# A change to a kernel

A Trainium2 kernel in raw Bass. Each change is traced through the code before it is run; then its result is given, and at the end why.

## The inputs

From the reference program:

~~~python
kernel_name = 'mk_flamingo_gated_d1_seqx_r8_08fc00'
~~~

The reference program's inputs, by name, type and shape:

~~~text
x: float32 [64, 128, 128]
ctx_768: float32 [64, 77, 96]
g_xattn: float32 [1]
g_ffn: float32 [1]
L0_xattn_Wq: float32 [128, 128]
L0_xattn_bq: float32 [128]
L0_xattn_Wk: float32 [96, 128]
L0_xattn_bk: float32 [128]
L0_xattn_Wv: float32 [96, 128]
L0_xattn_bv: float32 [128]
L0_xattn_Wo: float32 [128, 128]
L0_xattn_bo: float32 [128]
L0_ffn_router_w: float32 [32, 128]
L0_ffn_router_bias: float32 [32]
L0_ffn_gate_w: float32 [32, 128, 128]
L0_ffn_up_w: float32 [32, 128, 128]
L0_ffn_down_w: float32 [32, 128, 128]
L0_ffn_sgate_w: float32 [512, 128]
L0_ffn_sup_w: float32 [512, 128]
L0_ffn_sdown_w: float32 [128, 512]
~~~

## The kernel

This version passes the check below. Parts that the changes do not touch are left out, as marked.

~~~python
from contextlib import ExitStack
import concourse.bass as bass
from concourse import mybir
F32 = mybir.dt.float32
BF16 = mybir.dt.bfloat16
U32 = mybir.dt.uint32
I32 = mybir.dt.int32
ALU = mybir.AluOpType
ACT = mybir.ActivationFunctionType
AX_X = mybir.AxisListType.X
B, T, D = 64, 128, 128
NKV, CKV = 77, 96
NH = 16
HD = D // NH
CLAMP = 10000.0
EPS = 1e-5
E, H = 32, 128
TOPK = 4
HS = 512
NS = HS // 128
TOKENS = B * T
CHUNKS = B // 4
EARLY = 2
ROW = D + 1
STRIDE = TOKENS + 128
DUMMY = E * STRIDE
XROWS = DUMMY + 128
TILES = 288
U3 = 8
X_PARTS = (2, 14, 16, 32)
TG = TILES // U3
TW = 2 * U3 + 2
PADS_SP = 20
NOWHERE = 1 << 20
C_ID, C_TRI, C_ONE, C_IOTA, C_EOFF, C_T, C_DEST, C_STEP, C_PADD, C_P, C_MASK, C_IND, C_TIND, C_END = (
    0, 128, 256, 384, 416, 448, 458, 462, 466, 467, 468, 472, 480, 488)
W_Q, W_O, W_R, W_SG, W_SU, W_SD, W_END = 0, 128, 256, 288, 800, 1312, 1824
V_RB, V_BO, V_BQ, V_GX, V_GF, V_END = 0, 32, 160, 161, 162, 163
GH = 4
NG = NH // GH
GK = GH * NKV
CH = GK // 128
TAIL = GK - 128 * CH
FILLS = NG * CH // 4 + 1
GC = GH * HD + GH
GS = 4 * GC
def build(nc, x, ctxT, wkv, wts, vecs, consts, gu, dn, out):
    x_rows = nc.dram_tensor("x_rows", (XROWS, ROW), F32).ap()
    y_rows = nc.dram_tensor("y_rows", (TOKENS * TOPK, D), F32).ap()
    tab_dram = nc.dram_tensor("tab_dram", (TG, TW), I32).ap()
    with ExitStack() as stack:
        def sb(name, shape, dt=F32):
            return stack.enter_context(nc.sbuf_tensor(name, shape, dt))
        def sem(name):
            return stack.enter_context(nc.semaphore(name))
        def sems(name, n=2):
            return [sem(f"{name}{i}") for i in range(n)]
        cst = sb("cst", [128, C_END])
# ... lines 59 to 61 left out
        w_gu = sb("w_gu", [128, E * 2 * H])
        w_dn = sb("w_dn", [128, E * D])
        x_all = sb("x_all", [128, B * D])
        x2T_all = sb("x2T_all", [128, TOKENS])
        x2T = sb("x2T", [128, T])
        gates = sb("gates", [128, B * TOPK])
        tg = sb("tg", [128, 2])
        eps = sb("eps", [128, 1])
        bq_s = sb("bq_s", [128, 1])
# ... lines 71 to 74 left out
        ident = cst[:, C_ID:C_ID + 128]
# ... lines 76 to 100 left out
        payload = sb("payload", [128, 2, TOPK, ROW])
# ... lines 102 to 107 left out
        e4 = sb("e4", [128, TOPK])
        se4 = sb("se4", [128, 1])
        rse4 = sb("rse4", [128, 1])
# ... lines 111 to 133 left out
        pad = sb("pad", [128, ROW])
        xin = sb("xin", [128, U3, ROW])
        xT = sb("xT", [128, 2, 128])
        sg = sb("sg", [128, 2, H])
        h = sb("h", [128, 2, H])
        hT = sb("hT", [128, 2, 128])
        y_sb = sb("y_sb", [128, U3, D])
        didx = sb("didx", [128, U3], U32)
        ssg = sb("ssg", [128, 2, 512])
        hs = sb("hs", [128, 2, 512])
        yld = w_gu[:, 0:8 * TOPK * D].rearrange("p (s q k d) -> p s q k d", s=2, q=4, k=TOPK)
        acc = w_gu[:, 8 * TOPK * D:8 * (TOPK + 2) * D].rearrange("p (s k q d) -> p s k q d", s=2, k=2, q=4)
        ps = stack.enter_context(nc.psum_tensor("ps", [128, 8, 512], F32))
        bank = [ps[:, i, :] for i in range(8)]
        ps_p, ps_o, ps_f, ps_b = bank[4:8]
        ov = ps[:, 5:7, :].rearrange("p b n -> p (b n)")[:, 0:NG * GS].rearrange("p (g c) -> p g c", c=GS)
        s_cst, s_w, s_vec, s_wkv, s_moe = sem("s_cst"), sem("s_w"), sem("s_vec"), sem("s_wkv"), sem("s_moe")
        s_x = sems("s_x", 4)
        s_zero, s_tg, s_eps, s_bq, s_b2g = (sem(n) for n in ("s_zero", "s_tg", "s_eps", "s_bq", "s_b2g"))
        s_tri, s_base0, s_dest0, s_pad = sem("s_tri"), sem("s_base0"), sem("s_dest0"), sem("s_pad")
# ... lines 154 to 158 left out
        S = {n: sem(n) for n in names.split()}
# ... lines 160 to 163 left out
        t_step, t_tab, t_store, t_load, t_padded, t_padded2, t_basei, t_padidx = (sem(n) for n in (
            "t_step", "t_tab", "t_store", "t_load", "t_padded", "t_padded2", "t_basei", "t_padidx"))
        xin_in, y_sent = sems("xin_in", U3), sems("y_sent", U3)
        xT_p, xT_d, gu_p, sg_d, h_d, hT_p, hT_d, dn_p, y_d, didx_d = (sems(n, 4) for n in (
            "xT_p", "xT_d", "gu_p", "sg_d", "h_d", "hT_p", "hT_d", "dn_p", "y_d", "didx_d"))
        yld_in, out_sent = sems("yld_in"), sems("out_sent")
        sg_p, ssg_d, hs_d, sy_p, take_d, acc_d = (sem(n) for n in ("sg_p", "ssg_d", "hs_d", "sy_p", "take_d", "acc_d"))
        def need(eng, s, count):
            if not isinstance(count, int) or count > 0:
                eng.wait_ge(s, count)
        passed = sem("passed")
        def need_first(eng, s, count):
            need(eng, s, count)
            if not isinstance(count, int):
                eng.sem_inc(passed, 1)
        def pipeline(eng, step):
            for i in range(-2, 4):
                step(i, i % 2, lambda k, i=i: 0 <= i + k < B)
            with eng.Fori(1, B // 4 - 1) as j:
                for u in range(4):
                    step(4 * j + u, u % 2, lambda k: True)
            for i in range(B - 4, B + 3):
                step(i, i % 2, lambda k, i=i: 0 <= i + k < B)
        def upto(m, u, each, slots=2):
            return each * ((m - u) // slots) if isinstance(m, int) else each // slots * (m - u)
        def counts(eng, j, last=0, dma=False):
            per_body, each = (1, 16) if dma else (U3 // 4, 1)
            return [each * (per_body * j + k) if isinstance(j, int) else eng.snap(each * (per_body * j + k))
                    for k in range(last + 1)]
        def tile_done(eng, places, n, u):
            need(eng, places[u % len(places)], n[u // len(places) + 1])
        def numbers(eng, numbers_sb, at, n, top):
            return nc.values_load_multi_w_load_instructions(
                numbers_sb[0:1, bass.ds(at, n)], engines=[eng.engine], min_val=0, max_val=top,
                skip_runtime_bounds_check_because="the table is computed within its bounds")[1]
        block = stack.enter_context(nc.Block())
        @block.sync
        def _(sp):
            xv = x.rearrange("b t d -> t b d")
            def load_x(q):
                first, n = sum(X_PARTS[:q]), X_PARTS[q]
                sp.dma_start(x_all[:, first * D:(first + n) * D].rearrange("p (b d) -> p b d", d=D),
                             xv[:, first:first + n, :]).then_inc(s_x[q], 16)
            def load_ctx(m, u):
                sp.dma_start(ctx_sb[:, u, :], ctxT[:, bass.ds(m * NKV, NKV)]).then_inc(ctx_in[u], 16)
            load_x(0)
            sp.dma_start(vec[:, :], vecs).then_inc(s_vec, 16)
            sp.dma_start(cst[:, :], consts).then_inc(s_cst, 16)
            sp.dma_start(wkv_sb[:, :], wkv).then_inc(s_wkv, 16)
            load_ctx(0, 0)
# ... lines 214 to 225 left out
            def step(i, u, has):
                if has(2) and not (isinstance(i, int) and i < 0):
                    need(sp, kv_p, i + 1)
                    load_ctx(i + 2, u)
                if isinstance(i, int) and i in later:
                    later[i]()
            pipeline(sp, step)
            sp.wait_ge(t_basei, 1)
            def paddings(e):
                for first in numbers(sp, basei, 4 * e, 4, XROWS - 128):
                    sp.dma_start(x_rows[bass.ds(first, 128), :], pad[:, :]).then_inc(t_padded, 16)
            with sp.Fori(0, 2) as e:
                paddings(e)
            sp.wait_ge(t_tab, 2)
            sp.dma_start(tab_dram, tab[0:TG, :]).then_inc(t_store, 16)
            with sp.Fori(2, PADS_SP // 4) as e:
                paddings(e)
# ... lines 243 to 248 left out
                sp.wait_ge(sent[u], 64 * (B // 2))
            def load_tiles(j):
                firsts = numbers(sp, tab_sb, j * TW, U3, XROWS - 128)
                n = counts(sp, j - 1, U3 // 4) if not isinstance(j, int) or j else [0] * U3
                for u in range(U3):
                    tile_done(sp, didx_d, n, u)
                    sp.dma_start(xin[:, u, :], x_rows[bass.ds(firsts[u], 128), :]).then_inc(xin_in[u], 16)
            load_tiles(0)
            with sp.Fori(1, TG) as j:
                load_tiles(j)
            for u in range(U3):
                sp.wait_ge(y_sent[u], 16 * TG)
            yv = y_rows.rearrange("(t p k) d -> p t (k d)", p=T, k=TOPK)
            outv = out.rearrange("b t d -> t b d")
            def load_y(c, v):
                need(sp, acc_d, 4 * TOPK * (c - 1))
                sp.dma_start(yld[:, v, :, :, :].rearrange("p q k d -> p q (k d)"),
                             yv[:, bass.ds(4 * c, 4), :]).then_inc(yld_in[v], 16)
            def store(c, v):
                need(sp, acc_d, 4 * TOPK * (c + 1))
                sp.dma_start(outv[:, bass.ds(4 * c, 4), :], acc[:, v, 0, :, :]).then_inc(out_sent[v], 16)
            for v in range(2):
                load_y(v, v)
            with sp.Fori(0, CHUNKS // 2 - 1) as j:
                for v in range(2):
                    store(2 * j + v, v)
                    load_y(2 * j + v + 2, v)
            for v in range(2):
                store(CHUNKS - 2 + v, v)
            for v in range(2):
                sp.wait_ge(out_sent[v], 16 * (CHUNKS // 2))
        @block.gpsimd
        def _(pool):
            pool.wait_ge(s_cst, 16)
            nc.gpsimd.tensor_copy(dest[:, 1, :], cst[:, C_DEST:C_DEST + TOPK]).then_inc(s_dest0, 1)
            nc.gpsimd.memset(pad[:, 0:D], 0.0).then_inc(s_pad, 1)
            pool.wait_ge(s_pad, 1)
            nc.gpsimd.tensor_copy(pad[:, D:ROW].bitcast(U32), cst[:, C_PADD:C_PADD + 1]).then_inc(s_pad, 2)
            pool.wait_ge(s_b2g, 1)
            pool.wait_ge(s_dest0, 1)
            def step(i, u, has):
                o = 1 - u
                if isinstance(i, int) and i in (-2, 0, 3):
                    for q in {-2: (0,), 0: (1,), 3: (2, 3)}[i]:
                        pool.wait_ge(s_x[q], 16)
                if has(0):
                    need_first(pool, xn_d, i + 1)
                    xi = x_all[:, bass.ds(i * D, D)]
                    nc.gpsimd.tensor_tensor(xi, xi, bias2[:, :], ALU.add).then_inc(xb_d, 1)
                if has(2):
                    m = i + 2
                    need(pool, rs1_d, m + 1)
                    need(pool, xnT_p, m - 1)
                    need_first(pool, xn_d, m)
                    nc.gpsimd.tensor_tensor(xc[:, :], x_all[:, bass.ds(m * D, D)],
                                            mv1[:, u, 0:1].broadcast_to([128, D]), ALU.subtract).then_inc(xc_d, 1)
                    need(pool, xc_d, m + 1)
                    nc.gpsimd.tensor_tensor(xn[:, u, :], xc[:, :], rs1[:, u:u + 1].broadcast_to([128, D]),
                                            ALU.mult).then_inc(xn_d, 1)
                if has(-3):
                    m, v = i - 3, o
                    need(pool, pos_d, m + 1)
                    nc.gpsimd.tensor_tensor(prod[:, :, :], onehot[:, :, :],
                                            pos[:, :].unsqueeze(1).broadcast_to([128, TOPK, E]),
                                            ALU.mult).then_inc(prod_d, 1)
                    need(pool, sent[v], upto(m, v, 64))
                    need_first(pool, dest_d, m)
                    nc.gpsimd.tensor_copy(payload[:, v, :, D:ROW].rearrange("p k o -> p (k o)").bitcast(U32),
                                          dest[:, 1 - v, :]).then_inc(pidx_d, 1)
                    need(pool, pidx_d, m + 1)
                    nc.gpsimd.tensor_tensor(dest[:, v, :], dest[:, 1 - v, :], cst[:, C_STEP:C_STEP + TOPK],
                                            ALU.add).then_inc(dest_d, 1)
                    need_first(pool, slot_d, m + 1)
                    for k in range(TOPK):
                        nc.gpsimd.indirect_dma_start(
                            x_rows, bass.IndirectOffsetOnAxis(ap=slot[:, v, k:k + 1], axis=0),
                            payload[:, v, k, :], None).then_inc(sent[v], 16)
            pipeline(pool, step)
            pool.wait_ge(t_padidx, 1)
            pool.wait_ge(s_pad, 3)
            for e in range(PADS_SP, E):
                nc.gpsimd.indirect_dma_start(x_rows, bass.IndirectOffsetOnAxis(ap=padidx[:, e:e + 1], axis=0),
                                             pad[:, :], None).then_inc(t_padded2, 16)
            def scatter(n, u):
                if u % 2 == 0:
                    need_first(pool, y_d[(u + 1) % 4], n[(u + 1) // 4 + 1])
                nc.gpsimd.indirect_dma_start(
                    y_rows, bass.IndirectOffsetOnAxis(ap=didx[:, u:u + 1], axis=0), y_sb[:, u, :], None,
                    bounds_check=TOKENS * TOPK - 1, oob_is_err=False).then_inc(y_sent[u], 16)
            with pool.Fori(0, TG) as j:
                n = counts(pool, j, U3 // 4)
                for u in range(U3):
                    scatter(n, u)
        @block.scalar
        def _(act):
            act.wait_ge(s_vec, 16)
            nc.scalar.activation(tg[:, :], vec[:, V_GX:V_GF + 1], ACT.Tanh).then_inc(s_tg, 1)
            nc.scalar.mul(bq_s[:, :], vec[:, V_BQ:V_BQ + 1], HD ** -0.5).then_inc(s_bq, 1)
            nc.scalar.preload_act_table_set("natural_log_exp_and_others")
# ... lines 348 to 350 left out
            def step(i, u, has):
                o = 1 - u
                def relu(n):
                    p = prob[:, u, 2 * n:2 * n + 2, :]
                    need(act, diff_d, 2 * i + n + 1)
                    nc.scalar.activation(p, p, ACT.Relu, scale=-1.0).then_inc(relu_d, 1)
                def exp(n):
                    need(act, relu_d, 2 * i + n + 1)
                    p = prob[:, u, 2 * n:2 * n + 2, 0:128 * CH]
                    nc.scalar.activation(p, p, ACT.Exp, scale=-1.0).then_inc(exp_d, 1)
                def exp_tails():
                    need(act, relu_d, 2 * i)
                    nc.scalar.activation(ptail[:, o, :, 0:TAIL], prob[:, o, :, 128 * CH:GK], ACT.Exp,
                                         scale=-1.0).then_inc(exp_d, 1)
                def fill(f):
                    n = 4 if f < FILLS - 1 else NG // 2
                    need(act, pt_p, FILLS * (i - 1) + f + 1)
                    need(act, pv_p, FILLS * (i - 2) + f + 1)
                    nc.scalar.copy(pT[:, f, 0:n, :].rearrange("p a b -> p (a b)"), ps_p[:, 0:n * T]).then_inc(pt_d, 1)
# ... lines 370 to 429 left out
                if has(-2):
                    need(act, x2T_p, i - 1)
                    need(act, lg_p, i - 2)
                    nc.scalar.copy(x2T[:, :], ps_b[:, 0:T]).then_inc(x2T_d, 1)
                    nc.scalar.copy(x2T_all[:, bass.ds((i - 2) * T, T)], ps_b[:, 0:T]).then_inc(x2Ta_d, 1)
                if has(0):
                    exp(1)
            pipeline(act, step)
            nc.scalar.preload_act_table(ACT.Silu)
            def ssilu(n, u):
                need(act, sg_p, 2 * n + 1)
                need(act, hs_d, n - 1)
                nc.scalar.activation(ssg[:, u % 2, :], bank[u % 2][:, :], ACT.Silu).then_inc(ssg_d, 1)
            for n in range(4 * EARLY):
                ssilu(n, n % 4)
            def evac(n, u):
                tile_done(act, xT_p, n, u)
                nc.scalar.copy(xT[:, u % 2, :], bank[u % 2][:, 0:128]).then_inc(xT_d[u % 4], 1)
            def silu(n, u):
                tile_done(act, gu_p, n, u)
                nc.scalar.activation(sg[:, u % 2, :], bank[2 + u % 2][:, 0:H], ACT.Silu).then_inc(sg_d[u % 4], 1)
            def h_turned(n, u):
                tile_done(act, hT_p, n, u)
                nc.scalar.copy(hT[:, u % 2, :], bank[4 + u % 2][:, 0:128]).then_inc(hT_d[u % 4], 1)
            def body(j, first=False, last=False):
                n = counts(act, j, U3 // 4 + 1)
                for u in range(U3):
                    silu(n, u)
                    if not (first and u == 0):
                        h_turned(n, u - 1)
                    if not (last and u >= U3 - 2):
                        evac(n, u + 2)
            for u in range(2):
                evac(counts(act, 0, 1), u)
            body(0, first=True)
            with act.Fori(1, TG - 1) as j:
                body(j)
            body(TG - 1, last=True)
            h_turned(counts(act, TG - 1, U3 // 4), U3 - 1)
            with act.Fori(EARLY, CHUNKS) as j:
                for u in range(4):
                    ssilu(4 * j + u, u)
        @block.vector
        def _(dve):
# ... lines 474 to 478 left out
            dve.wait_ge(s_cst, 16)
            nc.vector.tensor_copy(tri[:, :], cst[:, C_TRI:C_TRI + 128]).then_inc(s_tri, 1)
            nc.vector.tensor_copy(ones[:, :], cst[:, C_ONE:C_ONE + 128]).then_inc(s_tri, 1)
            nc.vector.tensor_copy(base[:, 0, :], cst[:, C_EOFF:C_EOFF + E]).then_inc(s_base0, 1)
            dve.wait_ge(s_zero, 3)
            for n in range(2):
# ... lines 485 to 496 left out
            def step(i, u, has):
# ... lines 498 to 594 left out
                if has(-3):
                    need(dve, e4_d, i - 2)
                    nc.vector.reciprocal(rse4[:, :], se4[:, :]).then_inc(rse_d, 1)
                if has(-2):
                    m = i - 2
                    need(dve, rs2_d, m + 1)
                    need(dve, sent[u], upto(m, u, 64))
                    nc.vector.tensor_scalar(payload[:, u, :, 0:D], xi.unsqueeze(1).broadcast_to([128, TOPK, D]),
                                            mv2[:, 0:1], rs2[:, :], ALU.subtract, ALU.mult).then_inc(x2_d, 1)
                if has(-3):
                    m, v = i - 3, o
                    need(dve, prod_d, m + 1)
                    nc.vector.reduce_sum(slotf[:, :], prod[:, :, :], AX_X).then_inc(slotf_d, 1)
                    need(dve, rse_d, m + 1)
                    nc.vector.tensor_scalar(gates[:, bass.ds(m * TOPK, TOPK)], e4[:, :], rse4[:, :], tg[:, 1:2],
                                            ALU.mult, ALU.mult).then_inc(gate_d, 1)
                    need(dve, slotf_d, m + 1)
                    nc.vector.tensor_copy(slot[:, v, :], slotf[:, :]).then_inc(slot_d, 1)
            pipeline(dve, step)
            def shared_hidden(n, u):
                need(dve, ssg_d, n + 1)
                need(dve, sg_p, 2 * n + 2)
                need(dve, sy_p, 4 * (n - 1))
                nc.vector.tensor_tensor(hs[:, u % 2, :], ssg[:, u % 2, :], bank[2 + u % 2][:, :],
                                        ALU.mult).then_inc(hs_d, 1)
            def take(c):
                for q in range(4):
                    xq = x_all[:, bass.ds((4 * c + q) * D, D)]
                    need(dve, sy_p, 16 * c + 12 + q + 1)
                    nc.vector.scalar_tensor_tensor(out=xq, in0=bank[4 + q][:, 0:D], scalar=tg[:, 1:2], in1=xq,
                                                   op0=ALU.mult, op1=ALU.add).then_inc(take_d, 1)
            steps = [0]
            def link(ins):
                steps[0] += 1
                ins.then_inc(t_step, 1)
                dve.wait_ge(t_step, steps[0])
# ... lines 631 to 659 left out
            link(nc.vector.tensor_tensor(trow[:, :], row2[:, :], srow[:, :], ALU.add))
            nc.vector.tensor_scalar(tab[:, 0:U3], trow[:, :], float(DUMMY), None, ALU.add).then_inc(t_tab, 1)
            for n in range(1, 4 * EARLY):
                shared_hidden(n, n % 4)
                if n % 4 == 0:
                    take(n // 4 - 1)
            take(EARLY - 1)
            def hidden(n, u):
                tile_done(dve, sg_d, n, u)
                nc.vector.tensor_tensor(h[:, u % 2, :], sg[:, u % 2, :], bank[2 + u % 2][:, H:2 * H],
                                        ALU.mult).then_inc(h_d[u % 4], 1)
            def take_dest(n16, u):
                tile_done(dve, y_sent, n16, u - U3)
                nc.vector.tensor_copy(didx[:, u:u + 1], xin[:, u, D:ROW].bitcast(U32)).then_inc(didx_d[u % 4], 1)
            def result(n, u):
                tile_done(dve, dn_p, n, u)
                nc.vector.tensor_copy(y_sb[:, u % U3, :], bank[6 + u % 2][:, 0:D]).then_inc(y_d[u % 4], 1)
            def body(j, first=False):
                n, n16 = counts(dve, j, U3 // 4), counts(dve, j, dma=True)
                for u in range(U3):
                    hidden(n, u)
                    take_dest(n16, u)
                    if not (first and u < 2):
                        result(n, u - 2)
            body(0, first=True)
            with dve.Fori(1, TG) as j:
                body(j)
            for u in range(2):
                result(counts(dve, TG), u - 2)
            def combine(c, v, k):
                if k == 0:
                    need(dve, yld_in[v], 8 * (c - v) + 16)
                    need(dve, take_d, 4 * c + 4)
                else:
                    need(dve, acc_d, 4 * (TOPK * c + k))
                if k == 1:
                    need(dve, out_sent[v], 8 * (c - v))
                for q in range(4):
                    nc.vector.scalar_tensor_tensor(
                        out=acc[:, v, (k + 1) % 2, q, :], in0=yld[:, v, q, k, :],
                        scalar=gates[:, bass.ds((4 * c + q) * TOPK + k, 1)],
                        in1=acc[:, v, k % 2, q, :] if k else x_all[:, bass.ds((4 * c + q) * D, D)],
                        op0=ALU.mult, op1=ALU.add).then_inc(acc_d, 1)
            def chunk(c, v):
                for u in range(4):
                    shared_hidden(4 * c + u, u)
                    if u == 0:
                        take(c - 1)
                    combine(c - 1, 1 - v, u)
            done = (0, 0, 2, 5, EARLY * TOPK)
            for u in range(4):
                shared_hidden(4 * EARLY + u, u)
                for n in range(done[u], done[u + 1]):
                    combine(n // TOPK, n // TOPK % 2, n % TOPK)
            with dve.Fori(1, CHUNKS // 2 - 1) as j:
                chunk(2 * j + 1, 1)
                chunk(2 * j + 2, 0)
            chunk(CHUNKS - 1, 1)
            take(CHUNKS - 1)
            for k in range(TOPK):
                combine(CHUNKS - 1, 1, k)
        @block.tensor
        def _(pe):
            pe.wait_ge(s_cst, 16)
# ... lines 724 to 840 left out
            def shared_up(c, n, u):
                need(pe, ssg_d, n - 1)
                need(pe, hs_d, n - 1)
                for which, (at, bk) in enumerate(((W_SG, u % 2), (W_SU, 2 + u % 2))):
                    nc.tensor.matmul(bank[bk][:, :], w[:, at + 128 * u:at + 128 * (u + 1)],
                                     x2T_all[:, bass.ds(c * 512, 512)], start=True, stop=True).then_inc(sg_p, 1)
            def shared_down(n, u):
                need(pe, hs_d, n + 1)
                for q in range(4):
                    if u == 0:
                        need(pe, take_d, n - 4 + q + 1)
                    nc.tensor.matmul(bank[4 + q][:, 0:D], hs[:, u % 2, q * 128:(q + 1) * 128],
                                     w[:, W_SD + 128 * u:W_SD + 128 * (u + 1)], start=u == 0,
                                     stop=u == NS - 1).then_inc(sy_p, 1)
            pe.wait_ge(s_moe, 64)
            pe.wait_ge(base_d, B)
# ... lines 857 to 861 left out
            shared_down(4 * EARLY - 1, 3)
            pe.wait_ge(take_d, 4 * EARLY)
            pe.wait_ge(t_load, 16)
            def turn_x(n16, u):
                tile_done(pe, xin_in, n16, u)
                nc.tensor.transpose(bank[u % 2][:, 0:128], xin[:, u % U3, 0:D], ident).then_inc(xT_p[u % 4], 1)
            def gate_up(n, u, e):
                tile_done(pe, xT_d, n, u)
                nc.tensor.matmul(bank[2 + u % 2][:, 0:2 * H], xT[:, u % 2, :], w_gu[:, bass.ds(e * (2 * H), 2 * H)],
                                 start=True, stop=True).then_inc(gu_p[u % 4], 1)
            def turn_h(n, u):
                tile_done(pe, h_d, n, u)
                nc.tensor.transpose(bank[4 + u % 2][:, 0:128], h[:, u % 2, :], ident).then_inc(hT_p[u % 4], 1)
            def down(n, u, e):
                tile_done(pe, hT_d, n, u)
                nc.tensor.matmul(bank[6 + u % 2][:, 0:D], hT[:, u % 2, :], w_dn[:, bass.ds(e * D, D)], start=True,
                                 stop=True).then_inc(dn_p[u % 4], 1)
            def tiles(j, first=False, last=False):
                es = numbers(pe, tab_sb, j * TW + U3, U3 + 2, E - 1)
                n, n16 = counts(pe, j, U3 // 4), counts(pe, j, 2, dma=True)
                for u in range(U3):
                    gate_up(n, u, es[u + 2])
                    if not (first and u == 0):
                        turn_h(n, u - 1)
                    if not (last and u >= U3 - 2):
                        turn_x(n16, u + 2)
                    if not (first and u < 2):
                        down(n, u - 2, es[u])
                return es
            for u in range(2):
                turn_x(counts(pe, 0, 1, dma=True), u)
            tiles(0, first=True)
            with pe.Fori(1, TG - 1) as j:
                tiles(j)
            es = tiles(TG - 1, last=True)
            n = counts(pe, TG - 1, U3 // 4)
            turn_h(n, U3 - 1)
            down(n, U3 - 2, es[U3])
            tile_done(pe, y_d, n, U3 - 3)
            down(n, U3 - 1, es[U3 + 1])
            for u in range(4):
                pe.wait_ge(y_d[u], TILES // 4)
            shared_up(EARLY, 4 * EARLY, 0)
            for u in range(1, 4):
                shared_up(EARLY, 4 * EARLY + u, u)
                shared_down(4 * EARLY + u - 1, u - 1)
            with pe.Fori(EARLY + 1, CHUNKS) as c:
                for u in range(4):
                    shared_up(c, 4 * c + u, u)
                    shared_down(4 * c + u - 1, (u - 1) % 4)
            shared_down(B - 1, 3)
def kernel(**inp):
    import numpy as np
    import concourse.bacc as bacc
    from concourse.bass_utils import run_bass_kernel_spmd as run
    def arr(name):
        return np.asarray(inp[name])
    def rep(v):
        return np.broadcast_to(v, (128, v.size))
    p = np.arange(128)
    f = np.float32
    consts = np.zeros((128, C_END), f)
    consts[:, C_ID:C_ID + 128] = np.eye(128, dtype=f)
    consts[:, C_TRI:C_TRI + 128] = (p[:, None] < p[None, :])
    consts[:, C_ONE:C_ONE + 128] = 1
    consts[:, C_IOTA:C_IOTA + E] = np.arange(E)
    consts[:, C_EOFF:C_EOFF + E] = np.arange(E) * STRIDE
    consts[:, C_T:C_T + U3 + 2] = U3 * p[:, None] + np.arange(-2, U3)
    consts[:, C_DEST:C_DEST + TOPK] = p[:, None] * TOPK + np.arange(TOPK)
    consts[:, C_STEP:C_STEP + TOPK] = T * TOPK
    consts[:, C_PADD] = NOWHERE
    consts[:, C_P] = p
    consts[:, C_MASK:C_MASK + GH] = (p[:, None] // HD % GH == np.arange(GH))
    row = p[:, None] + 128 * np.arange(CH)
    consts[:, C_IND:C_IND + CH * GH] = (row[:, :, None] // NKV == np.arange(GH)).reshape(128, -1)
    for m in range(2):
        head = (128 * CH + np.arange(TAIL)) // NKV
        consts[64 * m:64 * m + TAIL, C_TIND + m * GH:C_TIND + (m + 1) * GH] = head[:, None] == np.arange(GH)
    sd = arr("L0_ffn_sdown_w").T.reshape(NS, 128, D).transpose(1, 0, 2).reshape(128, HS)
    wts = np.concatenate([arr("L0_xattn_Wq"), arr("L0_xattn_Wo"), arr("L0_ffn_router_w").T,
                          arr("L0_ffn_sgate_w").T, arr("L0_ffn_sup_w").T, sd], axis=1)
    vecs = np.concatenate([rep(arr("L0_ffn_router_bias")), rep(arr("L0_xattn_bo")),
                           arr("L0_xattn_bq")[:, None], rep(arr("g_xattn")), rep(arr("g_ffn"))], axis=1)
    ctxT = np.ones((CKV + 1, B * NKV), f)
    ctxT[:CKV] = arr("ctx_768").transpose(2, 0, 1).reshape(CKV, B * NKV)
    wkv = np.concatenate([np.concatenate([arr("L0_xattn_W" + c), arr("L0_xattn_b" + c)[None, :]]) for c in "kv"],
                         axis=1)
    gu = np.concatenate([arr("L0_ffn_gate_w"), arr("L0_ffn_up_w")], axis=1).transpose(2, 0, 1).reshape(D, E * 2 * H)
    dn = arr("L0_ffn_down_w").transpose(2, 0, 1).reshape(H, E * D)
    ins = {
        "x": arr("x"),
        "ctxT": ctxT, "wkv": wkv,
        "wts": wts, "vecs": vecs, "consts": consts, "gu": gu, "dn": dn,
    }
    ins = {k: np.ascontiguousarray(v) for k, v in ins.items()}
    nc = bacc.Bacc("TRN2", target_bir_lowering=False, num_devices=1)
    aps = [nc.dram_tensor(f"in_{k}", v.shape, mybir.dt.from_np(v.dtype), kind="ExternalInput").ap()
           for k, v in ins.items()]
    out = nc.dram_tensor("out", (B, T, D), F32, kind="ExternalOutput").ap()
    build(nc, *aps, out)
    r = run(nc, [{f"in_{k}": v for k, v in ins.items()}], core_ids=[0])
    return r.results[0]["out"]
~~~

## The check

Each version is built for the chip and then run in the instruction-level simulator with its race detector on. The run must end, and the outputs must be finite and agree with the reference within bounds. A version can fail by a data race, a semaphore race, a deadlock, NaN or inf, wrong values, a read of memory that it has not written, or a refusal by the build. The simulator fills memory that was never written with NaN and refuses most reads of bytes that still belong to an earlier tile.

## Change 1, to the kernel above

~~~diff
--- before.py
+++ after.py
@@ -21,19 +21,22 @@
 TOKENS = B * T
 CHUNKS = B // 4
 EARLY = 2
-ROW = D + 1
+MID = 12
+ROW = D + 2
 STRIDE = TOKENS + 128
 DUMMY = E * STRIDE
 XROWS = DUMMY + 128
 TILES = 288
-U3 = 8
+U3 = 18
 X_PARTS = (2, 14, 16, 32)
 TG = TILES // U3
 TW = 2 * U3 + 2
+PER = 2
+UNIT_AT = (0, 4, 9, 13)
 PADS_SP = 20
 NOWHERE = 1 << 20
 C_ID, C_TRI, C_ONE, C_IOTA, C_EOFF, C_T, C_DEST, C_STEP, C_PADD, C_P, C_MASK, C_IND, C_TIND, C_END = (
-    0, 128, 256, 384, 416, 448, 458, 462, 466, 467, 468, 472, 480, 488)
+    0, 128, 256, 384, 416, 448, 468, 472, 476, 477, 478, 482, 490, 498)
 W_Q, W_O, W_R, W_SG, W_SU, W_SD, W_END = 0, 128, 256, 288, 800, 1312, 1824
 V_RB, V_BO, V_BQ, V_GX, V_GF, V_END = 0, 32, 160, 161, 162, 163
 GH = 4
@@ -64,7 +67,6 @@
         x_all = sb("x_all", [128, B * D])
         x2T_all = sb("x2T_all", [128, TOKENS])
         x2T = sb("x2T", [128, T])
-        gates = sb("gates", [128, B * TOPK])
         tg = sb("tg", [128, 2])
         eps = sb("eps", [128, 1])
         bq_s = sb("bq_s", [128, 1])
@@ -138,14 +140,13 @@
         h = sb("h", [128, 2, H])
         hT = sb("hT", [128, 2, 128])
         y_sb = sb("y_sb", [128, U3, D])
-        didx = sb("didx", [128, U3], U32)
         ssg = sb("ssg", [128, 2, 512])
         hs = sb("hs", [128, 2, 512])
-        yld = w_gu[:, 0:8 * TOPK * D].rearrange("p (s q k d) -> p s q k d", s=2, q=4, k=TOPK)
-        acc = w_gu[:, 8 * TOPK * D:8 * (TOPK + 2) * D].rearrange("p (s k q d) -> p s k q d", s=2, k=2, q=4)
+        yld = w_gu[:, 0:16 * TOPK * D].rearrange("p (s q k d) -> p s q k d", s=4, q=4, k=TOPK)
         ps = stack.enter_context(nc.psum_tensor("ps", [128, 8, 512], F32))
         bank = [ps[:, i, :] for i in range(8)]
         ps_p, ps_o, ps_f, ps_b = bank[4:8]
+        ps_xT, ps_gu, ps_hT, ps_dn, ps_g, ps_u, ps_y = bank[0], bank[1:3], bank[3], bank[4], bank[5], bank[6], bank[7]
         ov = ps[:, 5:7, :].rearrange("p b n -> p (b n)")[:, 0:NG * GS].rearrange("p (g c) -> p g c", c=GS)
         s_cst, s_w, s_vec, s_wkv, s_moe = sem("s_cst"), sem("s_w"), sem("s_vec"), sem("s_wkv"), sem("s_moe")
         s_x = sems("s_x", 4)
@@ -164,9 +165,9 @@
         t_step, t_tab, t_store, t_load, t_padded, t_padded2, t_basei, t_padidx = (sem(n) for n in (
             "t_step", "t_tab", "t_store", "t_load", "t_padded", "t_padded2", "t_basei", "t_padidx"))
         xin_in, y_sent = sems("xin_in", U3), sems("y_sent", U3)
-        xT_p, xT_d, gu_p, sg_d, h_d, hT_p, hT_d, dn_p, y_d, didx_d = (sems(n, 4) for n in (
-            "xT_p", "xT_d", "gu_p", "sg_d", "h_d", "hT_p", "hT_d", "dn_p", "y_d", "didx_d"))
-        yld_in, out_sent = sems("yld_in"), sems("out_sent")
+        xT_p, xT_d, gu_p, sg_d, h_d, hT_p, hT_d, dn_p, y_d = (sems(n, PER) for n in (
+            "xT_p", "xT_d", "gu_p", "sg_d", "h_d", "hT_p", "hT_d", "dn_p", "y_d"))
+        yld_in, out_sent = sems("yld_in", 4), sems("out_sent")
         sg_p, ssg_d, hs_d, sy_p, take_d, acc_d = (sem(n) for n in ("sg_p", "ssg_d", "hs_d", "sy_p", "take_d", "acc_d"))
         def need(eng, s, count):
             if not isinstance(count, int) or count > 0:
@@ -187,11 +188,21 @@
         def upto(m, u, each, slots=2):
             return each * ((m - u) // slots) if isinstance(m, int) else each // slots * (m - u)
         def counts(eng, j, last=0, dma=False):
-            per_body, each = (1, 16) if dma else (U3 // 4, 1)
-            return [each * (per_body * j + k) if isinstance(j, int) else eng.snap(each * (per_body * j + k))
-                    for k in range(last + 1)]
+            per_body, each = (1, 16) if dma else (U3 // PER, 1)
+            return [None] * dma + [each * (per_body * j + k) if isinstance(j, int) else eng.to_reg(each * (per_body * j + k))
+                    for k in range(0 if dma else -1, last + 1)]
         def tile_done(eng, places, n, u):
-            need(eng, places[u % len(places)], n[u // len(places) + 1])
+            need(eng, places[u % len(places)], n[u // len(places) + 2])
+        def after(ins, places, n, u):
+            count = n[u // len(places) + 2]
+            return ins._wait_ge(places[u % len(places)], count)
+        def bodies(eng, body):
+            body(0, shared=True, first=True)
+            with eng.Fori(1, MID) as j:
+                body(j, shared=True)
+            with eng.Fori(MID, TG - 1) as j:
+                body(j, shared=False)
+            body(TG - 1, shared=False, last=True)
         def numbers(eng, numbers_sb, at, n, top):
             return nc.values_load_multi_w_load_instructions(
                 numbers_sb[0:1, bass.ds(at, n)], engines=[eng.engine], min_val=0, max_val=top,
@@ -249,9 +260,8 @@
                 sp.wait_ge(sent[u], 64 * (B // 2))
             def load_tiles(j):
                 firsts = numbers(sp, tab_sb, j * TW, U3, XROWS - 128)
-                n = counts(sp, j - 1, U3 // 4) if not isinstance(j, int) or j else [0] * U3
                 for u in range(U3):
-                    tile_done(sp, didx_d, n, u)
+                    need(sp, y_sent[u], 16 * j)
                     sp.dma_start(xin[:, u, :], x_rows[bass.ds(firsts[u], 128), :]).then_inc(xin_in[u], 16)
             load_tiles(0)
             with sp.Fori(1, TG) as j:
@@ -261,29 +271,30 @@
             yv = y_rows.rearrange("(t p k) d -> p t (k d)", p=T, k=TOPK)
             outv = out.rearrange("b t d -> t b d")
             def load_y(c, v):
-                need(sp, acc_d, 4 * TOPK * (c - 1))
+                if c >= 4:
+                    sp.wait_ge(acc_d, TOPK * (c - 3))
                 sp.dma_start(yld[:, v, :, :, :].rearrange("p q k d -> p q (k d)"),
-                             yv[:, bass.ds(4 * c, 4), :]).then_inc(yld_in[v], 16)
+                             yv[:, 4 * c:4 * c + 4, :]).then_inc(yld_in[v], 16)
             def store(c, v):
-                need(sp, acc_d, 4 * TOPK * (c + 1))
-                sp.dma_start(outv[:, bass.ds(4 * c, 4), :], acc[:, v, 0, :, :]).then_inc(out_sent[v], 16)
-            for v in range(2):
-                load_y(v, v)
-            with sp.Fori(0, CHUNKS // 2 - 1) as j:
-                for v in range(2):
-                    store(2 * j + v, v)
-                    load_y(2 * j + v + 2, v)
-            for v in range(2):
-                store(CHUNKS - 2 + v, v)
+                sp.wait_ge(acc_d, TOPK * (c + 1))
+                sp.dma_start(outv[:, 4 * c:4 * c + 4, :],
+                             x_all[:, 4 * c * D:4 * (c + 1) * D].rearrange("p (q d) -> p q d", d=D)).then_inc(
+                                 out_sent[v], 16)
+            for c in range(4):
+                load_y(c, c)
+            for c in range(CHUNKS):
+                store(c, c % 2)
+                if c + 4 < CHUNKS:
+                    load_y(c + 4, c % 4)
             for v in range(2):
                 sp.wait_ge(out_sent[v], 16 * (CHUNKS // 2))
         @block.gpsimd
         def _(pool):
             pool.wait_ge(s_cst, 16)
             nc.gpsimd.tensor_copy(dest[:, 1, :], cst[:, C_DEST:C_DEST + TOPK]).then_inc(s_dest0, 1)
-            nc.gpsimd.memset(pad[:, 0:D], 0.0).then_inc(s_pad, 1)
+            nc.gpsimd.memset(pad[:, :], 0.0).then_inc(s_pad, 1)
             pool.wait_ge(s_pad, 1)
-            nc.gpsimd.tensor_copy(pad[:, D:ROW].bitcast(U32), cst[:, C_PADD:C_PADD + 1]).then_inc(s_pad, 2)
+            nc.gpsimd.tensor_copy(pad[:, D:D + 1].bitcast(U32), cst[:, C_PADD:C_PADD + 1]).then_inc(s_pad, 2)
             pool.wait_ge(s_b2g, 1)
             pool.wait_ge(s_dest0, 1)
             def step(i, u, has):
@@ -313,7 +324,7 @@
                                             ALU.mult).then_inc(prod_d, 1)
                     need(pool, sent[v], upto(m, v, 64))
                     need_first(pool, dest_d, m)
-                    nc.gpsimd.tensor_copy(payload[:, v, :, D:ROW].rearrange("p k o -> p (k o)").bitcast(U32),
+                    nc.gpsimd.tensor_copy(payload[:, v, :, D:D + 1].rearrange("p k o -> p (k o)").bitcast(U32),
                                           dest[:, 1 - v, :]).then_inc(pidx_d, 1)
                     need(pool, pidx_d, m + 1)
                     nc.gpsimd.tensor_tensor(dest[:, v, :], dest[:, 1 - v, :], cst[:, C_STEP:C_STEP + TOPK],
@@ -331,12 +342,12 @@
                                              pad[:, :], None).then_inc(t_padded2, 16)
             def scatter(n, u):
                 if u % 2 == 0:
-                    need_first(pool, y_d[(u + 1) % 4], n[(u + 1) // 4 + 1])
+                    need_first(pool, y_d[(u + 1) % PER], n[(u + 1) // PER + 2])
                 nc.gpsimd.indirect_dma_start(
-                    y_rows, bass.IndirectOffsetOnAxis(ap=didx[:, u:u + 1], axis=0), y_sb[:, u, :], None,
+                    y_rows, bass.IndirectOffsetOnAxis(ap=xin[:, u, D:D + 1].bitcast(U32), axis=0), y_sb[:, u, :], None,
                     bounds_check=TOKENS * TOPK - 1, oob_is_err=False).then_inc(y_sent[u], 16)
             with pool.Fori(0, TG) as j:
-                n = counts(pool, j, U3 // 4)
+                n = counts(pool, j, U3 // PER)
                 for u in range(U3):
                     scatter(n, u)
         @block.scalar
@@ -444,29 +455,33 @@
                 ssilu(n, n % 4)
             def evac(n, u):
                 tile_done(act, xT_p, n, u)
-                nc.scalar.copy(xT[:, u % 2, :], bank[u % 2][:, 0:128]).then_inc(xT_d[u % 4], 1)
+                nc.scalar.copy(xT[:, u % 2, :], ps_xT[:, 0:128]).then_inc(xT_d[u % PER], 1)
             def silu(n, u):
                 tile_done(act, gu_p, n, u)
-                nc.scalar.activation(sg[:, u % 2, :], bank[2 + u % 2][:, 0:H], ACT.Silu).then_inc(sg_d[u % 4], 1)
+                nc.scalar.activation(sg[:, u % 2, :], ps_gu[u % 2][:, 0:H], ACT.Silu).then_inc(sg_d[u % PER], 1)
             def h_turned(n, u):
                 tile_done(act, hT_p, n, u)
-                nc.scalar.copy(hT[:, u % 2, :], bank[4 + u % 2][:, 0:128]).then_inc(hT_d[u % 4], 1)
-            def body(j, first=False, last=False):
-                n = counts(act, j, U3 // 4 + 1)
+                nc.scalar.copy(hT[:, u % 2, :], ps_hT[:, 0:128]).then_inc(hT_d[u % PER], 1)
+            def mixed_silu(j, k):
+                unit = 4 * (EARLY + j) + k
+                need(act, sg_p, 2 * unit + 1)
+                need(act, hs_d, unit - 1)
+                nc.scalar.activation(ssg[:, k % 2, :], ps_g[:, :], ACT.Silu).then_inc(ssg_d, 1)
+            def body(j, shared, first=False, last=False):
+                n = counts(act, j, U3 // PER + 1)
                 for u in range(U3):
                     silu(n, u)
                     if not (first and u == 0):
                         h_turned(n, u - 1)
                     if not (last and u >= U3 - 2):
                         evac(n, u + 2)
+                    if shared and u in UNIT_AT:
+                        mixed_silu(j, UNIT_AT.index(u))
             for u in range(2):
                 evac(counts(act, 0, 1), u)
-            body(0, first=True)
-            with act.Fori(1, TG - 1) as j:
-                body(j)
-            body(TG - 1, last=True)
-            h_turned(counts(act, TG - 1, U3 // 4), U3 - 1)
-            with act.Fori(EARLY, CHUNKS) as j:
+            bodies(act, body)
+            h_turned(counts(act, TG - 1, U3 // PER), U3 - 1)
+            with act.Fori(EARLY + MID, CHUNKS) as j:
                 for u in range(4):
                     ssilu(4 * j + u, u)
         @block.vector
@@ -606,7 +621,7 @@
                     need(dve, prod_d, m + 1)
                     nc.vector.reduce_sum(slotf[:, :], prod[:, :, :], AX_X).then_inc(slotf_d, 1)
                     need(dve, rse_d, m + 1)
-                    nc.vector.tensor_scalar(gates[:, bass.ds(m * TOPK, TOPK)], e4[:, :], rse4[:, :], tg[:, 1:2],
+                    nc.vector.tensor_scalar(payload[:, v, :, D + 1:ROW].rearrange("p k o -> p (k o)"), e4[:, :], rse4[:, :], tg[:, 1:2],
                                             ALU.mult, ALU.mult).then_inc(gate_d, 1)
                     need(dve, slotf_d, m + 1)
                     nc.vector.tensor_copy(slot[:, v, :], slotf[:, :]).then_inc(slot_d, 1)
@@ -666,58 +681,51 @@
             take(EARLY - 1)
             def hidden(n, u):
                 tile_done(dve, sg_d, n, u)
-                nc.vector.tensor_tensor(h[:, u % 2, :], sg[:, u % 2, :], bank[2 + u % 2][:, H:2 * H],
-                                        ALU.mult).then_inc(h_d[u % 4], 1)
-            def take_dest(n16, u):
-                tile_done(dve, y_sent, n16, u - U3)
-                nc.vector.tensor_copy(didx[:, u:u + 1], xin[:, u, D:ROW].bitcast(U32)).then_inc(didx_d[u % 4], 1)
+                nc.vector.tensor_tensor(h[:, u % 2, :], sg[:, u % 2, :], ps_gu[u % 2][:, H:2 * H],
+                                        ALU.mult).then_inc(h_d[u % PER], 1)
             def result(n, u):
                 tile_done(dve, dn_p, n, u)
-                nc.vector.tensor_copy(y_sb[:, u % U3, :], bank[6 + u % 2][:, 0:D]).then_inc(y_d[u % 4], 1)
-            def body(j, first=False):
-                n, n16 = counts(dve, j, U3 // 4), counts(dve, j, dma=True)
+                nc.vector.tensor_scalar(y_sb[:, u % U3, :], ps_dn[:, 0:D], xin[:, u % U3, D + 1:ROW], None,
+                                        ALU.mult).then_inc(y_d[u % PER], 1)
+            def mixed_hidden(j, k):
+                unit = 4 * (EARLY + j) + k
+                need(dve, ssg_d, unit + 1)
+                need(dve, sg_p, 2 * unit + 2)
+                need(dve, sy_p, 4 * (unit - 1))
+                nc.vector.tensor_tensor(hs[:, k % 2, :], ssg[:, k % 2, :], ps_u[:, :], ALU.mult).then_inc(hs_d, 1)
+            def mixed_take(j):
+                c = EARLY + j
+                xs = x_all[:, bass.ds(c * 4 * D, 4 * D)]
+                need(dve, sy_p, 16 * c + 16)
+                nc.vector.scalar_tensor_tensor(out=xs, in0=ps_y[:, :], scalar=tg[:, 1:2], in1=xs,
+                                               op0=ALU.mult, op1=ALU.add).then_inc(take_d, 4)
+            def body(j, shared, first=False, last=False):
+                n = counts(dve, j, U3 // PER)
                 for u in range(U3):
                     hidden(n, u)
-                    take_dest(n16, u)
                     if not (first and u < 2):
                         result(n, u - 2)
-            body(0, first=True)
-            with dve.Fori(1, TG) as j:
-                body(j)
+                    if shared and u - 2 in UNIT_AT:
+                        mixed_hidden(j, UNIT_AT.index(u - 2))
+                if shared:
+                    mixed_take(j)
+            bodies(dve, body)
             for u in range(2):
                 result(counts(dve, TG), u - 2)
-            def combine(c, v, k):
-                if k == 0:
-                    need(dve, yld_in[v], 8 * (c - v) + 16)
-                    need(dve, take_d, 4 * c + 4)
-                else:
-                    need(dve, acc_d, 4 * (TOPK * c + k))
-                if k == 1:
-                    need(dve, out_sent[v], 8 * (c - v))
-                for q in range(4):
-                    nc.vector.scalar_tensor_tensor(
-                        out=acc[:, v, (k + 1) % 2, q, :], in0=yld[:, v, q, k, :],
-                        scalar=gates[:, bass.ds((4 * c + q) * TOPK + k, 1)],
-                        in1=acc[:, v, k % 2, q, :] if k else x_all[:, bass.ds((4 * c + q) * D, D)],
-                        op0=ALU.mult, op1=ALU.add).then_inc(acc_d, 1)
-            def chunk(c, v):
+            for c in range(EARLY + MID, CHUNKS):
                 for u in range(4):
                     shared_hidden(4 * c + u, u)
-                    if u == 0:
+                    if u == 0 and c > EARLY + MID:
                         take(c - 1)
-                    combine(c - 1, 1 - v, u)
-            done = (0, 0, 2, 5, EARLY * TOPK)
-            for u in range(4):
-                shared_hidden(4 * EARLY + u, u)
-                for n in range(done[u], done[u + 1]):
-                    combine(n // TOPK, n // TOPK % 2, n % TOPK)
-            with dve.Fori(1, CHUNKS // 2 - 1) as j:
-                chunk(2 * j + 1, 1)
-                chunk(2 * j + 2, 0)
-            chunk(CHUNKS - 1, 1)
             take(CHUNKS - 1)
-            for k in range(TOPK):
-                combine(CHUNKS - 1, 1, k)
+            for c in range(CHUNKS):
+                dve.wait_ge(yld_in[c % 4], 16 * (c // 4 + 1))
+                dve.wait_ge(take_d, 4 * (c + 1))
+                xs = x_all[:, 4 * c * D:4 * (c + 1) * D].rearrange("p (q d) -> p q d", d=D)
+                for k in range(TOPK):
+                    if k:
+                        dve.wait_ge(acc_d, TOPK * c + k)
+                    nc.vector.tensor_tensor(xs, xs, yld[:, c % 4, :, k, :], ALU.add).then_inc(acc_d, 1)
         @block.tensor
         def _(pe):
             pe.wait_ge(s_cst, 16)
@@ -862,53 +870,76 @@
             shared_down(4 * EARLY - 1, 3)
             pe.wait_ge(take_d, 4 * EARLY)
             pe.wait_ge(t_load, 16)
-            def turn_x(n16, u):
-                tile_done(pe, xin_in, n16, u)
-                nc.tensor.transpose(bank[u % 2][:, 0:128], xin[:, u % U3, 0:D], ident).then_inc(xT_p[u % 4], 1)
+            def turn_x(n16, n, u):
+                if u > 0:
+                    tile_done(pe, xT_d, n, u - 1)
+                after(nc.tensor.transpose(ps_xT[:, 0:128], xin[:, u % U3, 0:D], ident),
+                      xin_in, n16, u).then_inc(xT_p[u % PER], 1)
             def gate_up(n, u, e):
-                tile_done(pe, xT_d, n, u)
-                nc.tensor.matmul(bank[2 + u % 2][:, 0:2 * H], xT[:, u % 2, :], w_gu[:, bass.ds(e * (2 * H), 2 * H)],
-                                 start=True, stop=True).then_inc(gu_p[u % 4], 1)
+                after(nc.tensor.matmul(ps_gu[u % 2][:, 0:2 * H], xT[:, u % 2, :], w_gu[:, bass.ds(e * (2 * H), 2 * H)],
+                                       start=True, stop=True), xT_d, n, u).then_inc(gu_p[u % PER], 1)
             def turn_h(n, u):
-                tile_done(pe, h_d, n, u)
-                nc.tensor.transpose(bank[4 + u % 2][:, 0:128], h[:, u % 2, :], ident).then_inc(hT_p[u % 4], 1)
+                after(nc.tensor.transpose(ps_hT[:, 0:128], h[:, u % 2, :], ident),
+                      h_d, n, u).then_inc(hT_p[u % PER], 1)
             def down(n, u, e):
-                tile_done(pe, hT_d, n, u)
-                nc.tensor.matmul(bank[6 + u % 2][:, 0:D], hT[:, u % 2, :], w_dn[:, bass.ds(e * D, D)], start=True,
-                                 stop=True).then_inc(dn_p[u % 4], 1)
-            def tiles(j, first=False, last=False):
+                tile_done(pe, y_d, n, u - 1)
+                after(nc.tensor.matmul(ps_dn[:, 0:D], hT[:, u % 2, :], w_dn[:, bass.ds(e * D, D)], start=True,
+                                       stop=True), hT_d, n, u).then_inc(dn_p[u % PER], 1)
+            def units(j, k):
+                unit = 4 * (EARLY + j) + k
+                return unit if isinstance(unit, int) else pe.to_reg(unit)
+            def mixed_gate(j, k):
+                unit = units(j, k)
+                nc.tensor.matmul(ps_g[:, :], w[:, W_SG + 128 * k:W_SG + 128 * (k + 1)],
+                                 x2T_all[:, bass.ds((EARLY + j) * 512, 512)], start=True,
+                                 stop=True)._wait_ge(ssg_d, unit).then_inc(sg_p, 1)
+            def mixed_up(j, k):
+                unit = units(j, k)
+                nc.tensor.matmul(ps_u[:, :], w[:, W_SU + 128 * k:W_SU + 128 * (k + 1)],
+                                 x2T_all[:, bass.ds((EARLY + j) * 512, 512)], start=True,
+                                 stop=True)._wait_ge(hs_d, unit).then_inc(sg_p, 1)
+            def mixed_down(j, k):
+                unit = 4 * (EARLY + j) + k
+                need(pe, hs_d, unit + 1)
+                if k == 0:
+                    need(pe, take_d, unit)
+                for q in range(4):
+                    nc.tensor.matmul(ps_y[:, q * D:(q + 1) * D], hs[:, k % 2, q * 128:(q + 1) * 128],
+                                     w[:, W_SD + 128 * k:W_SD + 128 * (k + 1)], start=k == 0 and q == 0,
+                                     stop=k == NS - 1 and q == 3).then_inc(sy_p, 1)
+            def body(j, shared, first=False, last=False):
                 es = numbers(pe, tab_sb, j * TW + U3, U3 + 2, E - 1)
-                n, n16 = counts(pe, j, U3 // 4), counts(pe, j, 2, dma=True)
+                n, n16 = counts(pe, j, U3 // PER + 1), counts(pe, j, 2, dma=True)
                 for u in range(U3):
                     gate_up(n, u, es[u + 2])
+                    if shared and u in UNIT_AT:
+                        mixed_gate(j, UNIT_AT.index(u))
+                    if shared and u - 1 in UNIT_AT:
+                        mixed_up(j, UNIT_AT.index(u - 1))
+                    if shared and u - 3 in UNIT_AT:
+                        mixed_down(j, UNIT_AT.index(u - 3))
+                    if not (first and u < 2):
+                        down(n, u - 2, es[u])
                     if not (first and u == 0):
                         turn_h(n, u - 1)
                     if not (last and u >= U3 - 2):
-                        turn_x(n16, u + 2)
-                    if not (first and u < 2):
-                        down(n, u - 2, es[u])
-                return es
+                        turn_x(n16, n, u + 2)
+                if last:
+                    n = counts(pe, j, U3 // PER)
+                    down(n, U3 - 2, es[U3])
+                    turn_h(n, U3 - 1)
+                    down(n, U3 - 1, es[U3 + 1])
             for u in range(2):
-                turn_x(counts(pe, 0, 1, dma=True), u)
-            tiles(0, first=True)
-            with pe.Fori(1, TG - 1) as j:
-                tiles(j)
-            es = tiles(TG - 1, last=True)
-            n = counts(pe, TG - 1, U3 // 4)
-            turn_h(n, U3 - 1)
-            down(n, U3 - 2, es[U3])
-            tile_done(pe, y_d, n, U3 - 3)
-            down(n, U3 - 1, es[U3 + 1])
-            for u in range(4):
-                pe.wait_ge(y_d[u], TILES // 4)
-            shared_up(EARLY, 4 * EARLY, 0)
-            for u in range(1, 4):
-                shared_up(EARLY, 4 * EARLY + u, u)
-                shared_down(4 * EARLY + u - 1, u - 1)
-            with pe.Fori(EARLY + 1, CHUNKS) as c:
-                for u in range(4):
-                    shared_up(c, 4 * c + u, u)
-                    shared_down(4 * c + u - 1, (u - 1) % 4)
+                turn_x(counts(pe, 0, 1, dma=True), counts(pe, 0, 1), u)
+            bodies(pe, body)
+            for u in range(PER):
+                pe.wait_ge(y_d[u], TILES // PER)
+            pe.wait_ge(take_d, 4 * (EARLY + MID))
+            first = 4 * (EARLY + MID)
+            shared_up(EARLY + MID, first, 0)
+            for n in range(first + 1, B):
+                shared_up(n // 4, n, n % 4)
+                shared_down(n - 1, (n - 1) % 4)
             shared_down(B - 1, 3)
 def kernel(**inp):
     import numpy as np
~~~

### Trace

1. Hunks in order.
- Constants: `ROW` 129→130, `U3` 8→18 (`TG` = 16, `TW` = 38), new `MID`, `PER`, `UNIT_AT`; the `C_*` offsets move.
- Buffers: `gates`, `didx` and `acc` go; `yld` gets 4 slots; banks are renamed (`ps_xT` 0, `ps_gu` 1-2, `ps_hT` 3, `ps_dn` 4, `ps_g` 5, `ps_u` 6, `ps_y` 7).
- Semaphores: tile sets shrink from 4 to `PER`=2, `didx_d` goes, `yld_in` becomes 4. `counts` starts at k=-1; `after` and `bodies` are new.
- sync: `load_tiles` waits `y_sent`; `load_y` and `store` are unrolled, with output from `x_all`.
- gpsimd: full `pad` memset, index column `D:D+1`, scatter offsets from `xin`.
- scalar, vector, tensor: shared-expert units are mixed into tile bodies; the gate goes into the payload; `result` scales; combining becomes plain adds.

2. Constants. `C_T` needs 20 columns, 448..467; `C_DEST` 468, `C_STEP` 472, `C_PADD` 476, `C_P` 477, `C_MASK` 478, `C_IND` 482 with CH*GH = 8, `C_TIND` 490, end 498. These fit. 16*18 = 288 tiles. The table lines are left out; what they do with `U3` cannot be read. `yld` is 16*4*128 = 8192 columns, exactly `E * 2 * H`. `xin` and `y_sb` grow about 10 KiB together and `gates` gives 1 KiB back; the total cannot be formed. Semaphores: +20 from `xin_in`/`y_sent`, −22 from the tile sets and `didx_d`, +2 from `yld_in`: zero net.

3. Are the count indices right? `n` = [9j-1, 9j, 9j+1, ...]. Tile u waits `n[u//2+2]`: u=0 gives 9j+1, u=17 gives n[10] = 9j+9, u=-2 gives n[1] = 9j, u=-3 gives n[0] = 9j-1 (odd tiles 1..15 of the earlier body are eight, and 9(j-1)+8 agrees). The largest index is u=19: n[11], from `U3 // PER + 1` = 10, a list of 12. DMA: `[None, 16j, 16j+16, 16j+32]`, so u=0 takes 16(j+1) and u=18 takes 16(j+2). The final `counts(dve, TG)` gives n[1] = 144 = `TILES // PER`. All agree.

4. Does one `ps_xT` bank hold? `turn_x(u)` first waits `xT_d` of u-1, so the evacuation is finished. `xT[u%2]` is rewritten by `evac(u+2)` after `turn_x(u+2)`, issued behind `gate_up(u)`; the Trainium skill's TensorE page states that matmuls complete in program order. Closed.

5. `ps_gu`, `ps_hT`, `ps_dn`. `gate_up(u)` overwrites what `hidden(u-2)` read; `turn_h(u-2)`, one PE iteration earlier, carries the wait on `h_d`. `turn_h(u-1)` overwrites `ps_hT`; `down(u-2)` stands just before it and waits `hT_d` of u-2. `down(u)` waits `y_d` of u-1. At u=2 of the first body: `down(0)` has y_d count n[1] = 0, skipped, and hT_d 1. Every single bank has its reader's wait.

6. Removing `take_dest` removes DVE's wait on `y_sent`. What then protects `y_sb[u]`? `load_tiles` waits `y_sent[u]` ≥ 16j before loading, and result(j,u) follows xin_in, transpose, matmul and dn_p. The same wait protects the index and gate columns in `xin`, which the scatter and `result` read. The scatter waits `y_d` of the odd partner at n[(u+1)//2+2], and DVE issues the even result first; the VectorE queue is strict FIFO and an unheld DVE op follows the drain, so both are written before the odd increment. `y_sent` and `xin_in` have one DMA in flight per semaphore.

7. Gate column: who writes it? DVE writes `payload[:, v, :, D + 1:ROW]` at m=i-3; the `sent` wait for that m and slot was met one step earlier before the `0:D` write. Pool sends after `slot_d` ≥ m+1, which DVE increments after the gate instruction and after a wait on `slotf_d`. Padding rows get 0 from the full memset. `s_pad` still reaches 3. `result` takes PSUM in0 and an fp32 [128,1] SBUF scalar, legal on VectorE.

8. Mixed units at j=0: unit 8. PE issues gate at u=0 (sg_p 17), up at u=1 (18), down at u=3; the next gate is at u=4. ACT waits 2*8+1 = 17, DVE 18. `ps_g` reuse waits `ssg_d` ≥ unit, `ps_u` waits `hs_d` ≥ unit, and `ps_y` at k=0 waits `take_d` ≥ 8, which EARLY's two takes supplied. Last k: UNIT 13, hidden at 15, down at 16, all within 18. `mixed_take` needs sy_p 16c+16 = 48 at c=2, matching 4*(11+1), then adds 4 to `take_d`. For j=11, c=13: take_d reaches 56.

9. Does `ps_y` accumulate properly with `start=k == 0 and q == 0`? The first matmul clears the whole bank's bits; q=1..3 find clear bits and overwrite; k=1..3 add on disjoint columns. This is the first idiom on the Trainium skill's PSUM page. Correct values.

10. A wait cycle? PE iteration u waits for `down(u-2)`: y_d(u-3) from DVE iteration u-1, itself needing silu(u-1), already fed. `mixed_down` at UNIT+3 needs DVE's hidden at UNIT+2, which follows result(UNIT), fed by `down(UNIT)` at PE iteration UNIT+2. ACT's mixed silu follows `evac(u+2)`, which needs `turn_x(u+2)` later in PE iteration u; PE before it needs ACT and DVE only through iteration u-1, and earlier units. `mixed_gate` needs the previous silu, an earlier UNIT. Body end: `turn_x(18)` needs load (j+1,0), so scatter (j,0), so result(1), long done. No cycle.

11. Tail. PE waits y_d 144 each and take_d 56, so all eight banks are read out. Units 56..63: shared_down(60) needs take_d 57+q from take(14), which DVE runs after shared_hidden(60), whose sy_p 236 comes from unit 58. It closes.

12. Combining. sync waits all y_sent 256 before writing `yld` over `w_gu`, so every gate matmul is finished. Reload c waits acc_d 4(c-3), i.e. chunk c-4 summed. DVE waits yld_in 16(c//4+1), take_d 4(c+1), and acc_d between dependent adds; the store waits 4(c+1). `x_all` holds residual plus shared part; y carries the gate, including `tg`.

13. Remaining doubt: PE holds about 20 + 12 + 3 + 8 register values per body; the Trainium skill does not say how many exist, so this supports no failure.

14. Weighing: no printed line leaves a conflicting access open. The riskiest new access is the scatter's and `result`'s direct use of `xin`, closed by `need(sp, y_sent[u], 16 * j)`. The forecast is a pass, with doubt on registers, space and the unseen table code.

Verdict before the run: it passes the check (chance of passing: 77 in 100).

### Result

The version passed the check.

## Why change 1 passed

A near version failed with a data race:

~~~text
PsumBankConflict: PSUM bank conflict (core 0): Activation READ(ps) and the earlier PE WRITE(ps) both use PSUM bank 0, partitions 0-31, and nothing orders them: the earlier instruction is PE instruction #2866 and engine Activation is only synchronized with PE instructions through #2865.
Prior Instruction I-5080 :  PE Matmult wait:S[xin_in1]>=16 out=[dt.float32@ps_set:[[4096, 128], [1, 128]]] in=[dt.float32@cst_set:[[498, 128], [1, 128]], dt.float32@xin_set+130:[[2340, 128], [1, 128]]] start_tensor_calc=True stop_tensor_calc=True is_transpose=True tile_size=(128, 128) tile_position=(0, 0)  update:S[xT_p1]++1
[cut]
~~~

From that version to this one (the hunks that bear on the fault; one other is left out):

~~~diff
--- before.py
+++ after.py
@@ -190,10 +190,10 @@
         def counts(eng, j, last=0, dma=False):
             per_body, each = (1, 16) if dma else (U3 // PER, 1)
-            return [each * (per_body * j + k) if isinstance(j, int) else eng.to_reg(each * (per_body * j + k))
-                    for k in range(last + 1)]
+            return [None] * dma + [each * (per_body * j + k) if isinstance(j, int) else eng.to_reg(each * (per_body * j + k))
+                    for k in range(0 if dma else -1, last + 1)]
         def tile_done(eng, places, n, u):
-            need(eng, places[u % len(places)], n[u // len(places) + 1])
+            need(eng, places[u % len(places)], n[u // len(places) + 2])
         def after(ins, places, n, u):
-            count = n[u // len(places) + 1]
+            count = n[u // len(places) + 2]
             return ins._wait_ge(places[u % len(places)], count)
         def bodies(eng, body):
@@ -871,5 +871,7 @@
             pe.wait_ge(take_d, 4 * EARLY)
             pe.wait_ge(t_load, 16)
-            def turn_x(n16, u):
+            def turn_x(n16, n, u):
+                if u > 0:
+                    tile_done(pe, xT_d, n, u - 1)
                 after(nc.tensor.transpose(ps_xT[:, 0:128], xin[:, u % U3, 0:D], ident),
                       xin_in, n16, u).then_inc(xT_p[u % PER], 1)
@@ -908,5 +910,5 @@
             def body(j, shared, first=False, last=False):
                 es = numbers(pe, tab_sb, j * TW + U3, U3 + 2, E - 1)
-                n, n16 = counts(pe, j, U3 // PER), counts(pe, j, 2, dma=True)
+                n, n16 = counts(pe, j, U3 // PER + 1), counts(pe, j, 2, dma=True)
                 for u in range(U3):
                     gate_up(n, u, es[u + 2])
@@ -917,17 +919,17 @@
                     if shared and u - 3 in UNIT_AT:
                         mixed_down(j, UNIT_AT.index(u - 3))
+                    if not (first and u < 2):
+                        down(n, u - 2, es[u])
                     if not (first and u == 0):
                         turn_h(n, u - 1)
                     if not (last and u >= U3 - 2):
-                        turn_x(n16, u + 2)
-                    if not (first and u < 2):
-                        down(n, u - 2, es[u])
+                        turn_x(n16, n, u + 2)
                 if last:
                     n = counts(pe, j, U3 // PER)
+                    down(n, U3 - 2, es[U3])
                     turn_h(n, U3 - 1)
-                    down(n, U3 - 2, es[U3])
                     down(n, U3 - 1, es[U3 + 1])
             for u in range(2):
-                turn_x(counts(pe, 0, 1, dma=True), u)
+                turn_x(counts(pe, 0, 1, dma=True), counts(pe, 0, 1), u)
             bodies(pe, body)
             for u in range(PER):
~~~

The rule comes from the message and agrees with the Trainium skill's PSUM page: two engines must not touch one bank and quadrant unordered. Change 1 turns the alternating `bank[u % 2]` into the single `ps_xT`, bank 0. Each transpose therefore overwrites the bank that `evac` of the preceding tile reads.

The near version had only the `xin_in` wait in `turn_x`. Its message names bank 0, a transpose waiting `S[xin_in1]>=16` and updating `xT_p1`, so tile 1. Activation was synchronized only through the PE instruction before it, likely tile 0's transpose. The read is likely `evac` of tile 0.

This version adds `tile_done(pe, xT_d, n, u - 1)`. In the prologue `counts(pe, 0, 1)` is [-1, 0, 1], so tile 1 waits `xT_d[0]` at 1. At body tile 19 the wait for tile 18 takes n[11] = 9j+10, which the longer list provides.

Moving `down(n, u - 2, es[u])` ahead of `turn_h(n, u - 1)` puts its `hT_d` wait for u-2 before `ps_hT` is overwritten. With the old order `ps_hT` would likely race too (not run). The old index for `y_d` at u-1 = -3 was n[-1], the last count 9j+9, a likely hang in body 1 (not run).

On a chip. No chip run of this version is shown, and a pass in the simulator leaves that open.

The trace in hindsight. The forecast was right, and for the real cause: step 4 names the `xT_d` wait on tile u-1, and step 5 the order of `down` and `turn_h`.

Step 6 is false in "an unheld DVE op follows the drain": the Trainium skill's VectorE page says that a next op that is not held starts earlier. The step's conclusion still holds, by semaphores: `down` of the odd tile waits `y_d` of the even tile through `tile_done(pe, y_d, n, u - 1)`, and the odd tile's `result` waits `dn_p` of that matmul.

Step 4's "`turn_x(u)` first waits `xT_d` of u-1" omits `if u > 0`; tile 0 is covered by `pe.wait_ge(take_d, 4 * EARLY)`.

The pass settles the doubts of steps 2 and 13 on space and registers for this build. Step 2 left the table code unread.

To carry over. When a pipeline's alternating PSUM banks become one bank, check that each overwrite waits for the preceding tile's reader, at the prologue and at body edges, and that negative tile numbers do not wrap the count list.
